# A change to a kernel

A Trainium2 kernel in raw Bass. Each change is traced through the code before it is run; then its result is given, and at the end why.

## The reference

~~~python
import numpy as np
import jax
import jax.numpy as jnp
def _softmax(x, axis=-1):
    return jax.nn.softmax(x, axis=axis)
def _gelu(x):
    return jax.nn.gelu(x, approximate=True)
def _silu(x):
    return jax.nn.silu(x)
def _sigmoid(x):
    return jax.nn.sigmoid(x)
def _layernorm(x, axis=-1, eps=1e-05):
    m = jnp.mean(x, axis=axis, keepdims=True)
    v = jnp.var(x, axis=axis, keepdims=True)
    return (x - m) / jnp.sqrt(v + eps)
def _scatter_add(tgt, idx, src, axis=0):
    return tgt.at[idx].add(src)
def _segment_sum(src, seg, n):
    return jax.ops.segment_sum(src, seg, n)
kernel_name = 'mk_prb_d1_jaxref_r8_7efaf9'
def setup_inputs(seed: int=0):
    np.random.seed(seed)
    _w = jnp.asarray
    def _L0_attn_setup():
        import jax, jax.numpy as jnp
        import numpy as np
        import math
        N_HEADS = 16
        FACTOR = 5
        key = jax.random.key(seed)
        ks = jax.random.split(key, 9)
        B, T, D = (2, 256, 128)
        s = D ** (-0.5)
        return {'x': jax.random.normal(ks[0], (B, T, D), dtype=jnp.float32), 'Wq': jax.random.normal(ks[1], (D, D), dtype=jnp.float32) * s, 'bq': jnp.zeros((D,), dtype=jnp.float32), 'Wk': jax.random.normal(ks[2], (D, D), dtype=jnp.float32) * s, 'bk': jnp.zeros((D,), dtype=jnp.float32), 'Wv': jax.random.normal(ks[3], (D, D), dtype=jnp.float32) * s, 'bv': jnp.zeros((D,), dtype=jnp.float32), 'Wo': jax.random.normal(ks[4], (D, D), dtype=jnp.float32) * s, 'bo': jnp.zeros((D,), dtype=jnp.float32)}
    _L0_attn_in = _L0_attn_setup()
    def _L0_ffn_setup():
        import jax, jax.numpy as jnp
        import numpy as np
        import math
        MAX_NORM = 0.95
        CURVATURE = 1.0
        TOP_K = 2
        EPS = 1e-07
        def _project_to_ball(x):
            norm = jnp.clip(jnp.linalg.norm(x, axis=-1, keepdims=True), EPS, None)
            scale = jnp.where(norm > MAX_NORM, MAX_NORM / norm, jnp.ones_like(norm))
            return x * scale
        key = jax.random.key(seed)
        ks = jax.random.split(key, 8)
        B, N, D, E, F = (2, 256, 128, 8, 512)
        x = jax.random.normal(ks[0], (B, N, D), dtype=jnp.float32)
        c = jax.random.normal(ks[1], (E, D), dtype=jnp.float32)
        centroids = c / jnp.linalg.norm(c, axis=-1, keepdims=True) * 0.5
        Wp = jax.random.normal(ks[2], (D, D), dtype=jnp.float32) * 0.02
        bp = jnp.zeros((D,), dtype=jnp.float32)
        W1 = jax.random.normal(ks[3], (E, D, F), dtype=jnp.float32) * 0.02
        b1 = jnp.zeros((E, F), dtype=jnp.float32)
        W2 = jax.random.normal(ks[4], (E, F, D), dtype=jnp.float32) * 0.02
        b2 = jnp.zeros((E, D), dtype=jnp.float32)
        return {'x': x, 'centroids': centroids, 'Wp': Wp, 'bp': bp, 'W1': W1, 'b1': b1, 'W2': W2, 'b2': b2}
    _L0_ffn_in = _L0_ffn_setup()
    _d = {'L0_attn_x': _L0_attn_in['x'], 'L0_attn_Wq': _L0_attn_in['Wq'], 'L0_attn_bq': _L0_attn_in['bq'], 'L0_attn_Wk': _L0_attn_in['Wk'], 'L0_attn_bk': _L0_attn_in['bk'], 'L0_attn_Wv': _L0_attn_in['Wv'], 'L0_attn_bv': _L0_attn_in['bv'], 'L0_attn_Wo': _L0_attn_in['Wo'], 'L0_attn_bo': _L0_attn_in['bo'], 'L0_ffn_centroids': _L0_ffn_in['centroids'], 'L0_ffn_Wp': _L0_ffn_in['Wp'], 'L0_ffn_bp': _L0_ffn_in['bp'], 'L0_ffn_W1': _L0_ffn_in['W1'], 'L0_ffn_b1': _L0_ffn_in['b1'], 'L0_ffn_W2': _L0_ffn_in['W2'], 'L0_ffn_b2': _L0_ffn_in['b2']}
    _x0 = _d['L0_attn_x']
    _d['L0_attn_x'] = jax.random.normal(jax.random.fold_in(jax.random.key(seed), 1), (32, 256, 128), dtype=_x0.dtype)
    del _x0
    return _d
def reference(L0_attn_x, L0_attn_Wq, L0_attn_bq, L0_attn_Wk, L0_attn_bk, L0_attn_Wv, L0_attn_bv, L0_attn_Wo, L0_attn_bo, L0_ffn_centroids, L0_ffn_Wp, L0_ffn_bp, L0_ffn_W1, L0_ffn_b1, L0_ffn_W2, L0_ffn_b2):
    def _L0_attn_ref(x, Wq, bq, Wk, bk, Wv, bv, Wo, bo):
        import jax, jax.numpy as jnp
        import numpy as np
        import math
        N_HEADS = 16
        FACTOR = 5
        B, T, D = x.shape
        H = N_HEADS
        Hd = D // H
        scale = Hd ** (-0.5)
        def proj(W, b):
            return (x @ W + b).reshape(B, T, H, Hd).transpose(0, 2, 1, 3)
        q = proj(Wq, bq)
        k = proj(Wk, bk)
        v = proj(Wv, bv)
        q_norm = jnp.sum(jnp.abs(q), axis=-1)
        u = min(int(FACTOR * math.log(T)), T)
        _, index = jax.lax.top_k(q_norm, u)
        scores = jnp.einsum('bhqd,bhkd->bhqk', q, k) * scale
        causal = jnp.tril(jnp.ones((T, T), dtype=bool))
        scores = jnp.where(causal, scores, -jnp.inf)
        sel_scores = jnp.take_along_axis(scores, index[..., None], axis=2)
        sel_attn = jax.nn.softmax(sel_scores, axis=-1)
        sel_out = jnp.einsum('bhut,bhtd->bhud', sel_attn, v)
        attn_output = jnp.zeros_like(q)
        bI = jnp.arange(B)[:, None, None]
        hI = jnp.arange(H)[None, :, None]
        attn_output = attn_output.at[bI, hI, index].set(sel_out)
        out = attn_output.transpose(0, 2, 1, 3).reshape(B, T, D)
        return out @ Wo + bo
    def _L0_ffn_ref(x, centroids, Wp, bp, W1, b1, W2, b2):
        import jax, jax.numpy as jnp
        import numpy as np
        import math
        MAX_NORM = 0.95
        CURVATURE = 1.0
        TOP_K = 2
        EPS = 1e-07
        def _project_to_ball(x):
            norm = jnp.clip(jnp.linalg.norm(x, axis=-1, keepdims=True), EPS, None)
            scale = jnp.where(norm > MAX_NORM, MAX_NORM / norm, jnp.ones_like(norm))
            return x * scale
        B, N, D = x.shape
        E = centroids.shape[0]
        x_hyper = _project_to_ball(x @ Wp + bp)
        c_proj = _project_to_ball(centroids)
        x_norm_sq = jnp.sum(x_hyper * x_hyper, axis=-1)
        c_norm_sq = jnp.sum(c_proj * c_proj, axis=-1)
        x_norm_sq = jnp.clip(x_norm_sq, None, 0.99)
        c_norm_sq = jnp.clip(c_norm_sq, None, 0.99)
        dot = jnp.einsum('bnd,ed->bne', x_hyper, c_proj)
        diff_sq = jnp.maximum(x_norm_sq[..., None] + c_norm_sq - 2.0 * dot, 0.0)
        denom = (1.0 - x_norm_sq)[..., None] * (1.0 - c_norm_sq) + EPS
        arg = jnp.clip(1.0 + 2.0 * diff_sq / denom, 1.0 + EPS, None)
        dist = jnp.arccosh(arg)
        routing_logits = -dist / math.sqrt(CURVATURE)
        top_v, top_i = jax.lax.top_k(routing_logits, TOP_K)
        top_w = jax.nn.softmax(top_v, axis=-1)
        comb = jnp.sum(jax.nn.one_hot(top_i, E, dtype=x.dtype) * top_w[..., None], axis=2)
        h = jax.nn.gelu(jnp.einsum('bnd,edf->bnef', x, W1) + b1, approximate=False)
        y = jnp.einsum('bnef,efd->bned', h, W2) + b2
        out = jnp.einsum('bne,bned->bnd', comb, y)
        return out
    x = L0_attn_x
    xn = _layernorm(x, axis=-1)
    x = x + _L0_attn_ref(xn, L0_attn_Wq, L0_attn_bq, L0_attn_Wk, L0_attn_bk, L0_attn_Wv, L0_attn_bv, L0_attn_Wo, L0_attn_bo) + _L0_ffn_ref(xn, L0_ffn_centroids, L0_ffn_Wp, L0_ffn_bp, L0_ffn_W1, L0_ffn_b1, L0_ffn_W2, L0_ffn_b2)
    return x
_drawn_inputs = setup_inputs
def setup_inputs(seed=0):
    import zlib
    import numpy as np
    out = dict(_drawn_inputs(seed))
    spreads = {'L0_attn_bq': (0.0, 0.1),
     'L0_attn_bk': (0.0, 0.8),
     'L0_attn_bv': (0.0, 0.1),
     'L0_attn_bo': (0.0, 0.1),
     'L0_ffn_bp': (0.0, 0.1),
     'L0_ffn_b1': (0.0, 0.451),
     'L0_ffn_b2': (0.0, 0.1)}
    factors = {}
    for name, (base, spread) in spreads.items():
        noise = np.random.default_rng([zlib.crc32(name.encode()), seed]).standard_normal(out[name].shape)
        drawn = base * np.exp(spread * noise) if base else spread * noise
        out[name] = jnp.asarray(drawn.astype(out[name].dtype))
    for name, factor in factors.items():
        out[name] = (out[name] * factor).astype(out[name].dtype)
    return out
~~~

## The kernel

This version passes the check below. Parts that the changes do not touch are left out, as marked.

~~~python
import concourse.bass as bass
from concourse import mybir
from contextlib import ExitStack
import math
F32 = mybir.dt.float32
F32R = mybir.dt.float32r
BF16 = mybir.dt.bfloat16
I32 = mybir.dt.int32
U32 = mybir.dt.uint32
ALU = mybir.AluOpType
ACT = mybir.ActivationFunctionType
AX = mybir.AxisListType
P = 128
B, T, D = 32, 256, 128
H, HD = 16, 8
TOP_Q = min(int(5 * math.log(T)), T)
E, F = 8, 512
LN_EPS, EPS, MAX_NORM, MAX_SQ = 1e-5, 1e-7, 0.95, 0.99
TC = T // P
NT = B * TC
NTOK = B * T
# ... lines 22 to 28 left out
SPANS = ((0, 9), (9, 19), (19, B))
SN = SPANS[-1][0] * TC
TILE = 256
FULL = NTOK // TILE
LT = FULL + E - 1
LIST = LT * TILE
BW = D + 2
AW = BW + D
NOWHERE = 1 << 20
# ... lines 38 to 40 left out
WSLOTS = 3
SLOT_TILES = LT // WSLOTS
assert LT % WSLOTS == 0
BIG = 1e30
TINY = 1e-30
# ... lines 46 to 53 left out
class Chain:
    def __init__(self, eng, sem):
        self.eng, self.sem, self.n = eng, sem, 0
    def __call__(self, ins):
        self.n += 1
        ins.then_inc(self.sem, 1)
        self.eng.wait_ge(self.sem, self.n)
class Nth:
# ... lines 62 to 75 left out
    def upto(self, lag=0, each=1, part=None, ring=1):
        off = self.off - lag
        within = each if part is None else part + 1
        return self.it * (self.size // ring * each) + (off // ring * each + within)
class Space:
    def __init__(self, nc, stack, stage):
        self.nc, self.stack, self.stage = nc, stack, stage
    def sb(self, name, shape, dt=F32):
        return self.stack.enter_context(self.nc.sbuf_tensor(f"{self.stage}_{name}", shape, dt))
    def ps(self, name, shape, dt=F32):
        return self.stack.enter_context(self.nc.psum_tensor(f"{self.stage}_{name}", shape, dt))
    def sem(self, name):
        return self.stack.enter_context(self.nc.semaphore(f"{self.stage}_{name}"))
def ds(start, size):
    return bass.ds(start, size)
def prepare(nc, k, early, a):
    with ExitStack() as stack:
# ... lines 93 to 112 left out
        loaded, consts, chain_v, chain_g = s.sem("loaded"), s.sem("consts"), s.sem("chain_v"), s.sem("chain_g")
        cn_ready, cscale_ready, cproj_ready = s.sem("cn_ready"), s.sem("cscale_ready"), s.sem("cproj_ready")
        tposed, t_copied, products, parts_ready, parts_moved = (s.sem(n) for n in (
# ... lines 116 to 141 left out
        def _(g):
            chain = Chain(g, chain_g)
# ... lines 144 to 156 left out
            g.iota(k.tile_start[:, :], pattern=[[TILE, LT]], base=0, channel_multiplier=0,
                   allow_small_or_imprecise_dtypes=True)
            g.iota(k.meta[:, :, 1, 0], pattern=[[P, NT]], base=0, channel_multiplier=1,
# ... lines 160 to 170 stand in the diff
            g.affine_select(out=k.ident[:, :], in_=k.ident[:, :], compare_op=ALU.not_equal, fill=1.0,
                            base=0, pattern=[[-1, P]], channel_multiplier=1)
            g.affine_select(out=k.minus_rest[:, :], in_=k.minus_rest[:, :], compare_op=ALU.is_ge, fill=0.0,
                            base=0, pattern=[[-1, P]], channel_multiplier=1)
            chain(g.affine_select(out=head_mask[:, :, :, :], in_=head_mask[:, :, :, :], compare_op=ALU.is_ge, fill=0.0,
                                  base=0, pattern=[[-HD * HG, NG], [-HD, HG], [0, TOP_Q]], channel_multiplier=1))
            chain(g.affine_select(out=head_mask[:, :, :, :], in_=head_mask[:, :, :, :], compare_op=ALU.is_ge, fill=0.0,
                                  base=HD - 1, pattern=[[HD * HG, NG], [HD, HG], [0, TOP_Q]], channel_multiplier=-1))
            g.tensor_tensor(pair_mask[:, :, :], head_mask[:, 0:2, :, :].rearrange("p g j r -> p g (j r)"),
                            head_mask[:, 2:4, :, :].rearrange("p g j r -> p g (j r)"), ALU.add).then_inc(consts, 1)
# ... lines 181 to 183 left out
        def _(v):
            chain = Chain(v, chain_v)
            v.wait_ge(loaded, 16 * len(loads))
            chain(v.tensor_tensor(cent_sq[:, :], cent[:, :], cent[:, :], ALU.mult))
            chain(v.tensor_reduce(cn[:, 0:1], cent_sq[:, :], AX.X, ALU.add))
            v.tensor_scalar(cn[:, 1:2], cn[:, 0:1], EPS * EPS, None, ALU.max).then_inc(cn_ready, 1)
            v.wait_ge(cscale_ready, 1)
            chain(v.tensor_scalar(cn[:, 3:4], cn[:, 2:3], MAX_NORM, 1.0, ALU.mult, ALU.min))
            v.tensor_scalar(cent_sq[:, :], cent[:, :], cn[:, 3:4], None, ALU.mult).then_inc(cproj_ready, 1)
# ... lines 193 to 197 left out
            chain(v.tensor_copy(c_t[:, :], ps_ct[:, :]))
            v.tensor_tensor(c_tsq[:, :], c_t[:, :], c_t[:, :], ALU.mult).then_inc(t_copied, 1)
# ... lines 200 to 202 left out
            chain(v.tensor_copy(row[:, G0:X0], ps_m[0:1, 2, :]))
            chain(v.tensor_copy(parts[:, 0, :], row[:, :]))
            chain(v.tensor_tensor(rest[:, :], row[:, :], parts[:, 0, :], ALU.subtract))
            chain(v.tensor_copy(parts[:, 1, :], rest[:, :]))
            chain(v.tensor_tensor(rest[:, :], rest[:, :], parts[:, 1, :], ALU.subtract))
            v.tensor_copy(parts[:, 2, :], rest[:, :]).then_inc(parts_ready, 1)
            v.wait_ge(consts, 1)
            chain(v.tensor_tensor(k.own_mask[:, :], pair_mask[:, 0, :], pair_mask[:, 1, :], ALU.add))
            v.tensor_scalar(k.q_mask[:, :], k.own_mask[:, :], SCALE, None, ALU.mult)
# ... lines 212 to 223 left out
class Early:
    def __init__(self, nc, s, a):
        self.x_in = s.sb("x_in", [P, 2, 2, TC, D])
        self.x_loaded = [s.sem(f"x_loaded{i}") for i in range(2)]
        self.x_d = a["x"].rearrange("(w b) (c p) d -> p w (b c) d", p=P, b=2)
    def load(self, eng, pair):
# ... lines 230 to 235 stand in the diff
    GN = max(e - b for b, e in SPANS) * TC
    with ExitStack() as stack:
        s = Space(nc, stack, "project")
# ... lines 239 to 243 left out
        roots = s.sb("roots", [P, B + LAG, 2, TC])
# ... lines 245 to 250 left out
        norm_sq = s.sb("norm_sq", [P, NT])
# ... lines 252 to 267 left out
        a_plus = s.sb("a_plus", [P, 2, NT])
        pick = s.sb("pick", [P, 2, NT])
        hot = s.sb("hot", [P, 2, NT, E], BF16)
        spot = s.sb("spot", [P, 2, E, NT])
        own_spot = s.sb("own_spot", [P, 2, E, NT])
        run = s.sb("run", [P, 2, E, NT])
        steps_up = s.sb("steps_up", [P, 2, E, NT])
# ... lines 275 to 285 left out
        xn_stored, w_loaded, w_stored = ([s.sem(f"{n}{i}") for i in range(2)] for n in ("xn_stored", "w_loaded", "w_stored"))
        (bias_stored, w_hi_made, w_made, stats_made, aggregated, var_ready, rstd_ready, xn_made, x_tposed, xt_copied,
         projected, kept) = (s.sem(n) for n in (
            "bias_stored", "w_hi_made", "w_made", "stats_made", "aggregated", "var_ready", "rstd_ready", "xn_made",
            "x_tposed", "xt_copied", "projected", "kept"))
        (shift_made, squared, summed, qn_tposed, qn_copied, topped, idx_stored, idx_loaded, idx_tposed, measured, chosen, ranked,
         place_links, rad_links, rad_made, root_made, last_made) = (s.sem(n) for n in (
# ... lines 293 to 309 left out
        def phase(b, lag):
            return (b.n - lag) // GB, (b.n - lag) % GB
        def own(g):
# ... lines 313 to 325 stand in the diff
            return ap.unsqueeze(1).to_broadcast([P, n, E])
        @block.sync
        def _(sp):
# ... lines 329 to 340 left out
            def store_idx(g):
                sp.wait_ge(topped, (g + 1) * (RANKS + 1))
                sp.dma_start(idx_of[:, g, :], idx_f[:, g, :]).then_inc(idx_stored, 16)
# ... lines 344 to 352 stand in the diff
                i = w.mod(2)
                sp.wait_ge(xn_made, w.upto(each=2))
                sp.dma_start(xn_d[:, ds(w.n, 1), :, :].rearrange("p w c d -> p (w c) d"),
                             xn[:, 2 * i:2 * i + 2, :, :].rearrange("p b c d -> p (b c) d")).then_inc(xn_stored[i], 16)
                if w.plus(2).exists:
                    early.load(sp, w.plus(2))
                if w.after(1):
                    store_w(w.plus(-1))
# ... lines 361 to 371 stand in the diff
                if g >= 0 and at == 3:
                    load_idx(g)
            for off in range(B // 2):
# ... lines 375 to 377 left out
            load_idx(2)
            store_idx(3)
# ... lines 380 to 387 stand in the diff
                sp.wait_ge(w_stored[i], 16 * (B // 4))
        @block.gpsimd
        def _(g_):
            def root(n):
# ... lines 392 to 396 left out
                g_.tensor_tensor(roots[:, n, first_col:last_col, :].rearrange("p a c -> p (a c)"),
                                 squares[:, n, first_col:last_col, :].rearrange("p a c -> p (a c)"),
                                 k.pow_mhalf[:, 0:(last_col - first_col) * TC], ALU.pow).then_inc(rstd_ready, 1)
                if n < B:
# ... lines 401 to 403 left out
                    g_.tensor_tensor(shift[:, n % XR, :], minus_mean[:, n % XR, :], roots[:, n, 0, :], ALU.mult
                                     ).then_inc(shift_made, 1)
            link = Chain(g_, measured)
            def measure(g, part):
                i, n, (b0, b1) = g % 2, width(g), SPANS[g]
                if part == 0:
                    g_.wait_ge(rstd_ready, b1 + LAG)
                    link(g_.tensor_scalar(xs[:, 0:n].rearrange("p (b c) -> p b c", c=TC), roots[:, b0 + LAG:b1 + LAG, 1, :],
                                          MAX_NORM, 1.0, ALU.mult, ALU.min))
                    link(g_.tensor_tensor(xsq[:, 0:n], xs[:, 0:n], xs[:, 0:n], ALU.mult))
                if part == 1:
                    link(g_.tensor_tensor(xsq[:, 0:n], xsq[:, 0:n], norm_sq[:, own(g)], ALU.mult))
                    link(g_.tensor_scalar(xsq[:, 0:n], xsq[:, 0:n], MAX_SQ, None, ALU.min))
                    link(g_.tensor_scalar(omx[:, 0:n], xsq[:, 0:n], -1.0, 1.0, ALU.mult, ALU.add))
                if part == 2:
                    if g >= 2:
                        g_.wait_ge(chosen, (g - 1) * CHOICES)
                    link(g_.tensor_tensor(diff[:, i, 0:n, :], over_experts(xsq[:, 0:n]), over_tokens(k.cent_sq[:, :], n), ALU.add))
                    link(g_.tensor_scalar(xs2[:, 0:n], xs[:, 0:n], -2.0, None, ALU.mult))
                if part == 3:
                    link(g_.tensor_tensor(prod[:, 0:n, :], k.qvg[:, own(g), G0:X0], over_experts(xs2[:, 0:n]), ALU.mult))
                    link(g_.tensor_tensor(diff[:, i, 0:n, :], diff[:, i, 0:n, :], prod[:, 0:n, :], ALU.add))
                if part == 4:
                    link(g_.tensor_scalar(diff[:, i, 0:n, :], diff[:, i, 0:n, :], 0.0, 2.0, ALU.max, ALU.mult))
                if part == 5:
                    link(g_.tensor_tensor(denom[:, i, 0:n, :], over_experts(omx[:, 0:n]), over_tokens(omc[:, :], n), ALU.mult))
                    link(g_.tensor_scalar(denom[:, i, 0:n, :], denom[:, i, 0:n, :], EPS, None, ALU.add))
            link(g_.tensor_scalar(omc[:, :], k.cent_sq[:, :], -1.0, 1.0, ALU.mult, ALU.add))
            for j in range(3):
                root(j)
            def step(b):
                root(b.n + 3)
# ... lines 436 to 447 left out
            root(B + 3)
            root(B + 4)
            for part in range(6):
                measure(len(SPANS) - 1, part)
            g_.wait_ge(rad_made, 1)
            g_.tensor_tensor(k.root[:, :, 0:SN], k.rad[:, :, 0:SN], k.pow_half[:, 0:2 * SN].rearrange("p (s n) -> p s n", s=2),
# ... lines 454 to 456 left out
        def _(v):
            def moments(b, between, after):
# ... lines 459 to 472 left out
                v.tensor_scalar(minus_mean[:, x, :], mv[:, x, :, 0], -1.0, None, ALU.mult)
                v.tensor_scalar(squares[:, b.n, 0, :], mv[:, x, :, 1], LN_EPS, None, ALU.add).then_inc(var_ready, 1)
            def sums(b):
# ... lines 476 to 478 left out
                v.tensor_reduce(q_norm[:, :, ds(b.n, 1), :].rearrange("p c b h -> p (c b) h"),
                                k.q_of(b).rearrange("p c (h d) -> p c h d", d=HD), AX.X, ALU.add, apply_absolute_value=True
                                ).then_inc(summed, 1)
            def rank(g, n):
# ... lines 483 to 489 left out
                elif n % 3 == 1:
# ... lines 491 to 559 left out
            def radicand(n0, n1):
# ... lines 561 to 563 left out
                v.tensor_tensor(k.rad[:, :, own_n], k.rad[:, :, own_n], a_plus[:, :, own_n], ALU.mult).then_inc(rad_made, 1)
# ... lines 565 to 573 left out
            chain = Chain(v, place_links)
# ... lines 575 to 587 left out
            v.tensor_scalar(k.last_tile[:, :, :], k.last_tile[:, :, :], 0, None, ALU.max).then_inc(last_made, 1)
# ... lines 589 to 592 left out
            for j in range(2):
                last = v.tensor_tensor(spot[:, j, :, :].rearrange("p e n -> p (e n)"),
                                       run[:, j, :, :].rearrange("p e n -> p (e n)"), ps_rank[j], ALU.add)
            chain(last)
            for j in range(2):
                last = v.tensor_tensor(own_spot[:, j, :, :], spot[:, j, :, :], hot[:, j, :, :].rearrange("p n e -> p e n"), ALU.mult)
            chain(last)
            for j in range(2):
                last = v.tensor_reduce(pick[:, j, :], own_spot[:, j, :, :].rearrange("p e n -> p n e"), AX.X, ALU.add)
            chain(last)
            v.tensor_copy(k.place[:, :, :], pick[:, :, :].rearrange("p s n -> p n s"))
            v.tensor_copy(k.meta[:, :, 0, 0], pick[:, 1, :])
            v.wait_ge(idx_tposed, 1)
            chain(v.tensor_copy(k.idx_col[:, :], ps_idx[0:SL, :]))
            v.tensor_scalar(k.minus_idx[:, :], k.idx_col[:, :], -1.0, None, ALU.mult)
        @block.tensor
        def _(pe):
# ... lines 610 to 643 left out
            for spans, columns in ((len(SPANS) - 1, slice(0, SN)), (len(SPANS), slice(SN, NT))):
# ... lines 645 to 655 left out
        def _(act):
# ... lines 657 to 667 left out
            def norm(b):
# ... lines 669 to 673 left out
                for c in range(TC):
                    last = act.activation(xn[:, x, c, :], x_in[:, x // 2, x % 2, c, :], ACT.Identity,
                                          bias=shift[:, x, c:c + 1], scale=roots[:, b.n, 0, c:c + 1])
# ... lines 677 to 680 left out
            def step(b):
# ... lines 682 to 696 left out
                act.activation(k.qvg[:, ds(b.n * TC, TC), :], ps_pr[i][:, :, 0:KEEP], ACT.Copy)
                act.activation(k.k_t[:, ds(b.n * T, T)], ps_k[i][:, :], ACT.Identity, bias=k.b_cols[:, 0:1])
                for c in range(TC):
                    last = act.activation(sq[:, i, c, :], ps_pr[i][:, c, X0:NP], ACT.Square,
                                          accum_out=norm_sq[:, ds(b.n * TC + c, 1)])
                last.then_inc(kept, 1)
            batches(step)
            copy_sums(QB - 1)
# ... lines 705 to 712 stand in the diff
        self.w = s.sb("w", [P, WSLOTS, WM], F32R)
        self.w_d = k.w_dram[:, :].rearrange("(e p) m -> p e m", p=P)
        self.w1_loaded, self.w2_loaded = ([s.sem(f"{n}{i}") for i in range(WSLOTS)] for n in ("w1_loaded", "w2_loaded"))
    def load_up(self, eng, i, e):
        eng.dma_start(self.w[:, i, 0:2 * F].bitcast(F32), self.w_d[:, ds(e, 1), 0:2 * F].rearrange("p e m -> p (e m)")
                      ).then_inc(self.w1_loaded[i], 16)
    def load_down(self, eng, i, e):
        eng.dma_start(self.w[:, i, 2 * F:WM].bitcast(F32), self.w_d[:, ds(e, 1), 2 * F:WM].rearrange("p e m -> p (e m)")
                      ).then_inc(self.w2_loaded[i], 16)
    def load_first(self, eng, i):
        e = eng.value_load(self.k.tile_expert[:, i, 1:2], min_val=0, max_val=E - 1)
        self.load_up(eng, i, e)
        self.load_down(eng, i, e)
def attend(nc, k, slots, a):
    RX, RA, RB, LEAD = 4, 5, 6, 5
    with ExitStack() as stack:
# ... lines 729 to 743 left out
        started = s.sb("started", [1, 2, LT, E])
        n_started = s.sb("n_started", [1, 2, LT])
        u = s.sb("u", [P, 2, NT])
        usum = s.sb("usum", [P, NT])
        row_a = s.sb("row_a", [P, RA, TC, AW])
        row_b = s.sb("row_b", [P, RB, TC, BW])
# ... lines 750 to 757 left out
        idx_loaded = [s.sem(f"idx_loaded{i}") for i in range(2)]
        x_loaded = [s.sem(f"x_loaded{i}") for i in range(RX)]
        a_loaded, a_sent = ([s.sem(f"{n}{i}") for i in range(RA)] for n in ("a_loaded", "a_sent"))
        b_loaded, b_sent = ([s.sem(f"{n}{i}") for i in range(RB)] for n in ("b_loaded", "b_sent"))
        (pick_made, q_gathered, q_masked, scored, maxed, exped, p_tposed,
         p_copied, valued, o_masked, o_turned, sel_made, placed, at_copied, out_made, based, back_made,
         inverted, a_meta, b_meta, weights_made, tables_made, tile_links, apart_made, back_too) = (s.sem(n) for n in (
            "pick_made", "q_gathered", "q_masked", "scored", "maxed",
            "exped", "p_tposed", "p_copied", "valued", "o_masked", "o_turned", "sel_made", "placed", "at_copied",
            "out_made", "based", "back_made", "inverted", "a_meta", "b_meta", "weights_made", "tables_made", "tile_links", "apart_made",
# ... lines 768 to 783 left out
        def _(sp):
            def load_x(b):
# ... lines 786 to 788 left out
                sp.dma_start(x_in[:, i, :, :], x_d[:, ds(b.n, 1), :, :].rearrange("p b c d -> p (b c) d")
                             ).then_inc(x_loaded[i], 16)
            def load_idx(b):
# ... lines 792 to 794 left out
                sp.dma_start(idx_row[:, i, :], idx_d[ds(b.n, 1), :].to_broadcast([P, NS])).then_inc(idx_loaded[i], 16)
            def load_a(b):
# ... lines 797 to 799 left out
                sp.dma_start(row_a[:, i, :, 0:D], xn_d[:, ds(b.n, 1), :, :].rearrange("p b c d -> p (b c) d")
                             ).then_inc(a_loaded[i], 16)
            def load_b(b):
                i = b.n % RB
                if b.after(RB):
# ... lines 805 to 814 stand in the diff
            load_b(first)
            load_b(first.plus(1))
            load_x(first.plus(1))
            load_b(first.plus(2))
            load_idx(first.plus(2))
            for n in range(3, RB):
                load_b(first.plus(n))
# ... lines 822 to 827 stand in the diff
                if b.plus(2).exists:
                    load_x(b.plus(2))
# ... lines 830 to 837 stand in the diff
                slots.load_first(sp, j)
        @block.gpsimd
        def _(g):
            def scatter_a(b):
# ... lines 842 to 844 left out
                for c in range(TC):
                    g.indirect_dma_start(out=k.rows_a_dram[:, :], in_=row_a[:, i, c, :], in_offset=None,
                                         out_offset=bass.IndirectOffsetOnAxis(ap=k.place[:, n + c, 0:1], axis=0)
                                         ).then_inc(a_sent[i], 16)
            def scatter_b(b):
                i, n = b.n % RB, b.n * TC
                g.wait_ge(b_loaded[i], 16 * (b.n // RB + 1))
                g.wait_ge(b_meta, b.upto())
                for c in range(TC):
# ... lines 854 to 863 stand in the diff
            batches(step)
            for n in range(B - LEAD, B):
                scatter_a(first.plus(n))
            for i in range(RA):
# ... lines 868 to 874 stand in the diff
                i = b.mod(2)
                if c == 0:
                    v.wait_ge(idx_loaded[i], b.upto(each=16, ring=2))
# ... lines 878 to 883 left out
            def mask_q(b):
# ... lines 885 to 888 left out
                v.tensor_tensor(q_sel[:, i, :], ps_q, k.q_mask[:, :], ALU.mult).then_inc(q_masked, 1)
            def maxes(b):
# ... lines 891 to 894 left out
                for half in range(2):
                    v.tensor_reduce(minus_max[:, i, 2 * half:2 * half + 2], ps_s[:, 2 * half:2 * half + 2, :], AX.X, ALU.max,
                                    negate=True).then_inc(maxed, 1)
            def mask_o(b):
# ... lines 899 to 902 left out
                v.tensor_tensor(o_t[:, i, :], ps_ot, k.own_mask[:, :], ALU.mult).then_inc(o_masked, 1)
            def back(b):
# ... lines 905 to 907 left out
                for g in range(2):
                    last = v.tensor_scalar(place_back[:, i, g, :], k.token_row[0:SL, :], k.idx_col[:, ds(b.n * NG + g, 1)],
                                           None, ALU.is_equal)
                last.then_inc(back_made, 1)
            def normalise(b):
# ... lines 913 to 917 left out
                v.tensor_tensor(sel[:, i, :].rearrange("p (g w) -> p g w", g=NG), ps_o2.rearrange("p (g w) -> p g w", g=NG),
                                rden[:, i, :].unsqueeze(2).to_broadcast([SL, NG, HG * HD]), ALU.mult).then_inc(sel_made, 1)
            def base(b):
# ... lines 921 to 925 left out
                v.tensor_tensor(row_a[:, i, :, BW:AW], ps_out.rearrange("p (c d) -> p c d", d=D), x_in[:, b.n % RX, :, :], ALU.add
                                ).then_inc(based, 1)
            def meta_a(b):
                v.tensor_copy(row_a[:, b.n % RA, :, D:BW], k.meta[:, b.n * TC:(b.n + 1) * TC, 0, :]).then_inc(a_meta, 1)
            def meta_b(b):
# ... lines 931 to 933 left out
                v.tensor_copy(row_b[:, i, :, D:BW], k.meta[:, b.n * TC:(b.n + 1) * TC, 1, :]).then_inc(b_meta, 1)
            tile_link = Chain(v, tile_links)
            def weights(n0, n1):
                own = slice(n0, n1)
                tile_link(v.tensor_tensor(u[:, :, own], k.root[:, :, own], k.arg[:, :, own], ALU.add))
                tile_link(v.reciprocal(u[:, :, own], u[:, :, own]))
                tile_link(v.tensor_tensor(usum[:, own], u[:, 0, own], u[:, 1, own], ALU.add))
                tile_link(v.reciprocal(usum[:, own], usum[:, own]))
# ... lines 942 to 965 stand in the diff
            meta_b(first.plus(1))
            for j in range(2):
# ... lines 968 to 976 left out
            def step(b):
# ... lines 978 to 987 left out
                v.reciprocal(rden[:, b.mod(2), :], den[:, b.mod(2), :]).then_inc(inverted, 1)
                normalise(b)
# ... lines 990 to 1000 stand in the diff
                    meta_b(b.plus(LEAD))
            batches(step)
# ... lines 1003 to 1005 left out
        def _(act):
            def back(b):
# ... lines 1008 to 1010 left out
                for n in range(2):
                    last = act.activation(apart[:, n, :], k.token_row[0:SL, :], ACT.Abs,
                                          bias=k.minus_idx[:, ds(b.n * NG + 2 + n, 1)])
# ... lines 1014 to 1016 left out
            def exps(b, half):
                i = b.mod(2)
                act.wait_ge(maxed, b.upto(each=2, part=half))
# ... lines 1020 to 1032 left out
            def turned(b, half):
                i = b.mod(2)
                act.wait_ge(p_tposed, b.upto(each=2, part=half))
# ... lines 1036 to 1054 left out
        def _(pe):
# ... lines 1056 to 1069 left out
            def scores(b):
                i = b.mod(2)
                for g in range(NG):
                    if b.after(1) and g % 2 == 0:
                        pe.wait_ge(exped, b.upto(lag=1, each=2, part=g // 2))
# ... lines 1075 to 1081 left out
            def turn(b, half):
                i = b.mod(2)
                pe.wait_ge(exped, b.upto(each=2, part=half))
                if b.after(1):
                    pe.wait_ge(p_copied, b.upto(lag=1, each=2, part=half))
# ... lines 1087 to 1147 left out
def experts(nc, k, slots, out):
    N = 2 * LT
    RING, PR, YT, YR, WR = 10, 4, 6, 8, WSLOTS
    with ExitStack() as stack:
# ... lines 1152 to 1170 left out
        rows_loaded = [s.sem(f"rows_loaded{i}") for i in range(RING)]
        partial_loaded = [s.sem(f"partial_loaded{i}") for i in range(PR)]
        scattered = [s.sem(f"scattered{i}") for i in range(YR)]
        x_tposed, x_hi_made, x_made, upped, gelued, h_hi_made, h_made, downed, y_made, y_tposed, y_copied = (s.sem(n) for n in (
# ... lines 1175 to 1178 left out
        partial_d = k.partial_dram[:, :].rearrange("(t p h) d -> t p (h d)", p=P, h=2)
# ... lines 1180 to 1308 left out
        def _(act):
            for j in range(N):
                i, n = j % 2, j % WR
                act.wait_ge(w2_loaded[n], 16 * (j // WR + 1))
                for half in range(2):
                    part = slice(2 * half, 2 * half + 2)
# ... lines 1315 to 1323 left out
                    act.activation(h_hi[:, i, part, :], h[:, i, part, :], ACT.Copy).then_inc(h_hi_made, 1)
        @block.vector
        def _(v):
# ... lines 1327 to 1334 left out
            def h_low(j):
                i = j % 2
                for half in range(2):
                    part = slice(2 * half, 2 * half + 2)
# ... lines 1339 to 1341 left out
                    v.tensor_tensor(h_lo[:, i, part, :], h[:, i, part, :], h_hi[:, i, part, :].bitcast(F32),
                                    ALU.subtract).then_inc(h_made, 1)
            def y_add(j):
# ... lines 1345 to 1349 left out
                v.tensor_scalar(y_t[:, j % YT, :], ps_y[:, :], bias[:, n, FC:FC + 1], None, ALU.add).then_inc(y_made, 1)
            def y_copy(j):
                r, own = j % YR, rows_of(j)
# ... lines 1353 to 1355 left out
                v.tensor_copy(dest[:, r, :], own[:, :, D])
                if second(j):
                    v.wait_ge(partial_loaded[j % PR], 16 * len(range(j, LT - 1, -PR)))
                for h_ in range(2):
                    before = partial[:, j % PR, h_, :] if second(j) else own[:, h_, BW:AW]
                    last = v.scalar_tensor_tensor(y_rows[:, r, h_, :], ps_r[:, h_, :], own[:, h_, D + 1:BW], before, ALU.mult, ALU.add)
# ... lines 1362 to 1374 left out
class Kept:
    def __init__(self, nc, s):
# ... lines 1377 to 1388 left out
        self.expert_id = s.sb("expert_id", [P, E])
        self.tile_start = s.sb("tile_start", [1, LT])
# ... lines 1391 to 1399 stand in the diff
        self.qvg = s.sb("qvg", [P, NT, KEEP])
        self.k_t = s.sb("k_t", [P, B * T])
        self.place = s.sb("place", [P, NT, 2], U32)
        self.tile_expert = s.sb("tile_expert", [1, WSLOTS, 2 * SLOT_TILES + 1], I32)
        self.arg = s.sb("arg", [P, 2, NT])
        self.rad = s.sb("rad", [P, 2, NT])
        self.root = s.sb("root", [P, 2, NT])
        self.starts = s.sb("starts", [P, 2, E])
# ... lines 1408 to 1414 stand in the diff
        self.rows_b_dram = nc.dram_tensor("rows_b_scratch", (LIST, BW), F32).ap()
        self.w_dram = nc.dram_tensor("w_scratch", (E * P, WM), F32).ap()
        self.idx_dram = nc.dram_tensor("idx_scratch", (B * H, TOP_Q), F32).ap()
    def q_of(self, b):
        return self.qvg[:, ds(b.n * TC, TC), 0:D]
# ... lines 1420 to 1432 left out
def kernel(**inputs):
# ... lines 1434 to 1438 left out
    for name in _INS:
        x = _np.ascontiguousarray(inputs[name])
        arrays[f"in_{name}"] = x
        args[name.split("_")[-1]] = nc.dram_tensor(f"in_{name}", x.shape, mybir.dt.from_np(x.dtype), kind="ExternalInput").ap()
# ... lines 1443 to 1446 left out
~~~

## The check

Each version is built for the chip and then run in the instruction-level simulator with its race detector on. The run must end, and the outputs must be finite and agree with the reference within bounds. A version can fail by a data race, a semaphore race, a deadlock, NaN or inf, wrong values, a read of memory that it has not written, or a refusal by the build. The simulator fills memory that was never written with NaN and refuses most reads of bytes that still belong to an earlier tile.

## Change 1, to the kernel above

~~~diff
--- before.py
+++ after.py
@@ -160,11 +160,9 @@
                    allow_small_or_imprecise_dtypes=True)
             g.iota(k.token_in_batch[:, :], pattern=[[P, TC]], base=0, channel_multiplier=1,
                    allow_small_or_imprecise_dtypes=True)
-            for unused in (k.unused_a, k.unused_b):
-                g.memset(unused[:, :, 0:D], 0.0)
-                g.memset(unused[:, :, D + 1:], 0.0)
-                last = g.memset(unused[:, :, D:D + 1], float(NOWHERE))
-            chain(last)
+            g.memset(k.unused[:, :, 0:D], 0.0)
+            g.memset(k.unused[:, :, D + 1:], 0.0)
+            chain(g.memset(k.unused[:, :, D:D + 1], float(NOWHERE)))
             g.tensor_copy(k.token_row[:, :], ramp_i[:, :])
             g.affine_select(out=k.later[:, :], in_=k.later[:, :], compare_op=ALU.is_ge, fill=0.0,
                             base=-1, pattern=[[1, T]], channel_multiplier=-1)
@@ -230,6 +228,12 @@
         i = pair.mod(2)
         eng.dma_start(self.x_in[:, i, :, :, :].rearrange("p b c d -> p (b c) d"),
                       self.x_d[:, ds(pair.n, 1), :, :].rearrange("p w c d -> p (w c) d")).then_inc(self.x_loaded[i], 16)
+def init_last(eng, k, j, experts_):
+    list_d, inited = ((k.rows_a_dram, k.a_inited), (k.rows_b_dram, k.b_inited))[j]
+    tiles_d = list_d[:, 0:BW].rearrange("(t p h) c -> t p h c", p=P, h=2)
+    for e in experts_:
+        t = eng.value_load(k.last_tile[:, j, e:e + 1], min_val=0, max_val=LT - 1)
+        eng.dma_start(tiles_d[ds(t, 1), :, :, :].rearrange("t p h c -> (t p) h c"), k.unused[:, :, :]).then_inc(inited, 16)
 def project(nc, k, early, a):
     XR = 4
     RANKS, CHOICES, LAG = 11, 14, 5
@@ -313,13 +317,6 @@
             return slice(SPANS[g][0] * TC, SPANS[g][1] * TC)
         def width(g):
             return (SPANS[g][1] - SPANS[g][0]) * TC
-        def init_last(eng, j, experts_):
-            list_d, unused, inited = ((k.rows_a_dram, k.unused_a, k.a_inited), (k.rows_b_dram, k.unused_b, k.b_inited))[j]
-            tiles_d = list_d[:, :].rearrange("(t p h) c -> t p (h c)", p=P, h=2)
-            for e in experts_:
-                t = eng.value_load(k.last_tile[:, j, e:e + 1], min_val=0, max_val=LT - 1)
-                eng.dma_start(tiles_d[ds(t, 1), :, :].rearrange("t p c -> (t p) c"),
-                              unused[:, :, :].rearrange("p h c -> p (h c)")).then_inc(inited, 16)
         def over_experts(ap):
             return ap.unsqueeze(2).to_broadcast([P, ap.shape[1], E])
         def over_tokens(ap, n):
@@ -344,9 +341,10 @@
             def load_idx(g):
                 sp.wait_ge(idx_stored, 16 * (g + 1))
                 sp.dma_start(idx_rows[g * 32:(g + 1) * 32, :], idx_quads[g * 32:(g + 1) * 32, :]).then_inc(idx_loaded, 16)
-            def init_rest(list_d, tile, inited):
-                sp.dma_start(list_d[NTOK:LIST, :].rearrange("(t p h) c -> p t (h c)", p=P, h=2),
-                             tile.unsqueeze(1).to_broadcast([P, LT - FULL, tile.shape[1]])).then_inc(inited, 16)
+            def init_rest(list_d, inited):
+                for t in range(FULL, LT):
+                    sp.dma_start(list_d[t * TILE:(t + 1) * TILE, 0:BW].rearrange("(p h) c -> p h c", h=2), k.unused[:, :, :]
+                                 ).then_inc(inited, 16)
             sp.dma_start(k.w_dram[:, 4 * F:WM].rearrange("(e p) m -> p e m", p=P), k.expert_bias[:, :, :]).then_inc(bias_stored, 16)
             load_w(pair_of(first))
             def step(w):
@@ -361,11 +359,9 @@
                 if w.plus(1).exists:
                     load_w(w.plus(1))
                 if w.n == 5:
-                    init_rest(k.rows_b_dram, k.unused_b[:, :, :].rearrange("p h c -> p (h c)"), k.b_inited)
+                    init_rest(k.rows_b_dram, k.b_inited)
                 if w.n == 7:
-                    init_rest(k.rows_a_dram, k.unused_a[:, :, :].rearrange("p h c -> p (h c)"), k.a_inited)
-                if w.n == 9:
-                    init_rest(k.partial_dram, k.zero_rows, k.partial_inited)
+                    init_rest(k.rows_a_dram, k.a_inited)
                 g, at = w.n // 4 - 2, w.n % 4
                 if g >= 0 and at == 2:
                     store_idx(g)
@@ -380,8 +376,7 @@
             load_idx(3)
             sp.wait_ge(idx_loaded, 64)
             sp.wait_ge(last_made, 1)
-            init_last(sp, 1, range(0, E // 2))
-            init_last(sp, 0, range(0, E // 2))
+            init_last(sp, k, 1, range(0, E // 2))
             sp.wait_ge(bias_stored, 16)
             for i in range(2):
                 sp.wait_ge(xn_stored[i], 16 * (B // 4))
@@ -705,8 +700,7 @@
             act.wait_ge(rad_made, 2)
             act.activation(k.root[:, :, SN:NT], k.rad[:, :, SN:NT], ACT.Sqrt)
             act.wait_ge(last_made, 1)
-            init_last(act, 1, range(E // 2, E))
-            init_last(act, 0, range(E // 2, E))
+            init_last(act, k, 1, range(E // 2, E))
 class Slots:
     def __init__(self, nc, k, s):
         self.k = k
@@ -805,10 +799,6 @@
                     sp.wait_ge(b_sent[i], 32 * (b.n // RB))
                 sp.dma_start(row_b[:, i, :, 0:D], xn_d[:, ds(b.n, 1), :, :].rearrange("p b c d -> p (b c) d")
                              ).then_inc(b_loaded[i], 16)
-            def init_partial(e):
-                partial_d = k.partial_dram[:, :].rearrange("(t p h) d -> t p (h d)", p=P, h=2)
-                t = sp.value_load(k.last_tile[:, 1, e:e + 1], min_val=0, max_val=LT - 1)
-                sp.dma_start(partial_d[ds(t, 1), :, :].rearrange("t p c -> (t p) c"), k.zero_rows).then_inc(k.partial_inited, 16)
             load_idx(first)
             load_idx(first.plus(1))
             load_x(first)
@@ -822,6 +812,7 @@
             for n in range(2):
                 load_a(first.plus(n))
             load_idx(first.plus(3))
+            init_last(sp, k, 0, range(0, E // 2))
             def step(b):
                 if b.plus(4).exists:
                     load_idx(b.plus(4))
@@ -830,8 +821,8 @@
                     load_a(b.plus(2))
                 if b.n > 0 and b.plus(LEAD).exists:
                     load_b(b.plus(LEAD))
-                if b.n < E:
-                    init_partial(b.n)
+                if b.n == 0:
+                    init_last(sp, k, 0, range(E // 2, E))
             batches(step)
             sp.wait_ge(tables_made, 1)
             for j in range(WSLOTS):
@@ -854,10 +845,10 @@
                     g.indirect_dma_start(out=k.rows_b_dram[:, :], in_=row_b[:, i, c, :], in_offset=None,
                                          out_offset=bass.IndirectOffsetOnAxis(ap=k.place[:, n + c, 1:2], axis=0)
                                          ).then_inc(b_sent[i], 16)
-            g.wait_ge(k.b_inited, 16 * (E + 1))
+            g.wait_ge(k.b_inited, 16 * (E + LT - FULL))
             def step(b):
                 if b.n == LEAD:
-                    g.wait_ge(k.a_inited, 16 * (E + 1))
+                    g.wait_ge(k.a_inited, 16 * (E + LT - FULL))
                 scatter_b(b)
                 if b.plus(-LEAD).exists:
                     scatter_a(b.plus(-LEAD))
@@ -868,7 +859,6 @@
                 g.wait_ge(a_sent[i], 32 * len(range(i, B, RA)))
             for i in range(RB):
                 g.wait_ge(b_sent[i], 32 * len(range(i, B, RB)))
-            g.wait_ge(k.partial_inited, 16 * (E + 1))
         @block.vector
         def _(v):
             def select(b, c):
@@ -942,24 +932,38 @@
                 for j in range(2):
                     last = v.tensor_tensor(k.meta[:, own, j, 1], u[:, j, own], usum[:, own], ALU.mult)
                 last.then_inc(weights_made, 1)
-            def tables():
-                for j in range(2):
-                    last = v.tensor_tensor(started[:, j, :, :], k.tile_start[:, :].unsqueeze(2).to_broadcast([1, LT, E]),
-                                           k.starts[0:1, j, :].unsqueeze(1).to_broadcast([1, LT, E]), ALU.is_ge)
-                tile_link(last)
-                tile_link(v.tensor_reduce(n_started[:, :, :], started[:, :, :, :], AX.X, ALU.add))
-                v.memset(k.tile_expert[:, :, 0:1], -1)
-                for j in range(2):
-                    last = v.tensor_scalar(k.tile_expert[:, :, 1 + j * SLOT_TILES:1 + (j + 1) * SLOT_TILES],
-                                           n_started[:, j, :].rearrange("o (w m) -> o w m", w=WSLOTS), -1.0, None, ALU.add)
-                last.then_inc(tables_made, 1)
-            def roots():
+            def tables(part):
+                if part < 2:
+                    last = v.tensor_tensor(started[:, part, :, :], k.tile_start[:, :].unsqueeze(2).to_broadcast([1, LT, E]),
+                                           k.starts[0:1, part, :].unsqueeze(1).to_broadcast([1, LT, E]), ALU.is_ge)
+                    if part == 1:
+                        tile_link(last)
+                elif part == 2:
+                    tile_link(v.tensor_reduce(n_started[:, :, :], started[:, :, :, :], AX.X, ALU.add))
+                else:
+                    v.memset(k.tile_expert[:, :, 0:1], -1)
+                    for j in range(2):
+                        last = v.tensor_scalar(k.tile_expert[:, :, 1 + j * SLOT_TILES:1 + (j + 1) * SLOT_TILES],
+                                               n_started[:, j, :].rearrange("o (w m) -> o w m", w=WSLOTS), -1.0, None, ALU.add)
+                    last.then_inc(tables_made, 1)
+            def late_weights(part):
                 own = slice(SN, NT)
-                tile_link(v.tensor_scalar(u[:, :, own], k.root[:, :, own], TINY, None, ALU.max))
-                tile_link(v.reciprocal(u[:, :, own], u[:, :, own]))
-                tile_link(v.tensor_tensor(u[:, :, own], u[:, :, own], k.rad[:, :, own], ALU.mult))
-                tile_link(v.tensor_tensor(u[:, :, own], u[:, :, own], k.root[:, :, own], ALU.add))
-                tile_link(v.tensor_scalar(k.root[:, :, own], u[:, :, own], 0.5, None, ALU.mult))
+                if part == 0:
+                    tile_link(v.tensor_scalar(u[:, :, own], k.root[:, :, own], TINY, None, ALU.max))
+                    tile_link(v.reciprocal(u[:, :, own], u[:, :, own]))
+                elif part == 1:
+                    tile_link(v.tensor_tensor(u[:, :, own], u[:, :, own], k.rad[:, :, own], ALU.mult))
+                    tile_link(v.tensor_tensor(u[:, :, own], u[:, :, own], k.root[:, :, own], ALU.add))
+                elif part == 2:
+                    tile_link(v.scalar_tensor_tensor(u[:, :, own], u[:, :, own], 0.5, k.arg[:, :, own], ALU.mult, ALU.add))
+                    tile_link(v.reciprocal(u[:, :, own], u[:, :, own]))
+                elif part == 3:
+                    tile_link(v.tensor_tensor(usum[:, own], u[:, 0, own], u[:, 1, own], ALU.add))
+                    tile_link(v.reciprocal(usum[:, own], usum[:, own]))
+                else:
+                    for j in range(2):
+                        last = v.tensor_tensor(k.meta[:, own, j, 1], u[:, j, own], usum[:, own], ALU.mult)
+                    last.then_inc(weights_made, 1)
             weights(0, SN)
             v.wait_ge(weights_made, 1)
             meta_b(first)
@@ -990,11 +994,10 @@
                 if b.plus(3).exists:
                     select(b.plus(3), 0)
                     select(b.plus(3), 1)
-                if b.n == 3:
-                    roots()
-                    weights(SN, NT)
-                if b.n == 6:
-                    tables()
+                if 5 <= b.n < 10:
+                    late_weights(b.n - 5)
+                if 16 <= b.n < 20:
+                    tables(b.n - 16)
                 if b.plus(LEAD).n == SN // TC:
                     v.wait_ge(weights_made, 2)
                 if b.n > 0 and b.plus(LEAD).exists:
@@ -1391,9 +1394,7 @@
         self.meta = s.sb("meta", [P, NT, 2, 2])
         self.token_in_batch = s.sb("token_in_batch", [P, TC])
         self.token_row = s.sb("token_row", [P, T])
-        self.unused_a = s.sb("unused_a", [P, 2, AW])
-        self.unused_b = s.sb("unused_b", [P, 2, BW])
-        self.zero_rows = self.unused_a[:, :, :].rearrange("p h c -> p (h c)")[:, D + 1:3 * D + 1]
+        self.unused = s.sb("unused", [P, 2, BW])
         self.pow_mhalf = s.sb("pow_mhalf", [P, NT])
         self.pow_half = s.sb("pow_half", [P, 2 * NT])
         self.cent_sq = s.sb("cent_sq", [P, E])
@@ -1408,7 +1409,7 @@
         self.last_tile = s.sb("last_tile", [1, 2, E], I32)
         self.idx_col = s.sb("idx_col", [SL, P])
         self.minus_idx = s.sb("minus_idx", [SL, P])
-        self.a_inited, self.b_inited, self.partial_inited = s.sem("a_inited"), s.sem("b_inited"), s.sem("partial_inited")
+        self.a_inited, self.b_inited = s.sem("a_inited"), s.sem("b_inited")
         self.xn_dram = nc.dram_tensor("xn_scratch", (NTOK, D), F32).ap()
         self.partial_dram = nc.dram_tensor("partial_scratch", (LIST, D), F32).ap()
         self.rows_a_dram = nc.dram_tensor("rows_a_scratch", (LIST, AW), F32).ap()
~~~

### Trace

1. The hunks, in order.
 - prepare: `k.unused_a` and `k.unused_b` become one `k.unused` [P, 2, BW], with three memsets and one `chain`.
 - New module function `init_last(eng, k, j, experts_)`, writing `list_d[:, 0:BW]`. The nested one in project goes.
 - `init_rest` writes one DMA per tile for t in FULL..LT-1, columns 0:BW. The call on `k.partial_dram` goes.
 - End of project: sp and act initialise list 1 only.
 - attend: `init_partial` goes. List 0's `init_last` runs before the batches and in step 0.
 - gpsimd waits become `16 * (E + LT - FULL)`, and the wait on `k.partial_inited` goes.
 - `tables` and `roots`/`weights` are cut into parts over steps 16-19 and 5-9.
 - Kept: `zero_rows`, `unused_a`, `unused_b` and `partial_inited` go.

2. Sizes. NTOK = 32*256 = 8192, so FULL = 32, LT = 32 + 7 = 39 and LIST = 9984. D = 128 gives BW = 130 and AW = 258. SN = 19... the last SPANS entry is (19, B), so `SPANS[-1][0] * TC` = 38 and SN // TC = 19.

3. New tile `k.unused`. The memsets cover columns 0:128, 129 and 128, which is all 130 in both halves. `chain` waits on the last of them. Its readers are DMAs on sp from w.n = 5 and later, as the old tiles' readers were. The space shrinks by 258*2*4 = 2064 bytes per partition.

4. Operands of the new DMAs. For list 0, `list_d[:, 0:BW]` viewed as "t p h c" has row step 258 and run 130. `tiles_d[ds(t, 1)]` merged to "(t p) h c" has shape [128, 2, 130], the shape of `k.unused[:, :, :]`. On the SBUF side dim 0 alone carries partitions. `init_rest` for t = 32 writes rows 8192..8447 and for t = 38 rows 9728..9983. Shapes agree.

5. Counts. `b_inited`: 7 DMAs from `init_rest`, 4 from sp and 4 from act, 15 in all. The wait is 16*(8 + 39 - 32) = 240 = 16*15. `a_inited`: 7 in project, 4 before attend's batches, 4 in step 0, again 240. Each wait needs the full total, so no subset of increments can meet it.

6. Can the moved list 0 initialisation stall gpsimd? At b.n = 5 gpsimd waits for `a_inited`. On sp the last four DMAs are issued in step 0, before step 1's `load_b(6)`, which waits for `b_sent[0]` of batch 0. That scatter needs only `b_inited`, which project's DMAs complete, and its meta. In step 0, `load_a(2)` is below RA = 5. No printed line closes a cycle. `last_tile` is safe for sp, which passed `sp.wait_ge(last_made, 1)` in project.

7. Late weights. The old order was roots: u = max(root, TINY), 1/u, times rad, plus root, root = 0.5*u; then u = root + arg. The new part 2 forms 0.5*u + arg in one `scalar_tensor_tensor`, the same argument order as in `y_add`'s neighbour `y_copy`. Values agree. Part 4 at step 9 brings `weights_made` to 2. The wait for 2 comes at b.n + 5 = 19, so b.n = 14. `meta_b` for batches up to 18 reads only columns that `weights(0, SN)` made. Each dependent op waits through `tile_link`, which the Trainium skill asks for on VectorE, whose pipeline drain does not make a same-engine read-after-write safe.

8. Tables. Steps 16, 17, 18 and 19 run parts 0-3. Part 0 has no link, but part 1's link waits for a later instruction of VectorE's strict FIFO, as the old pair did, and two steps pass before the reduce. `tables_made` rises once at step 19, and sp waits for it after the batches. That terminates.

9. Removed writers. Who now writes `partial_dram`? Before, `init_rest` wrote rows 8192..9983 and `init_partial` wrote each expert's last tile with zeros. Both are gone. What remains is experts' own scatter of list A results. Its destination comes from `v.tensor_copy(dest[:, r, :], own[:, :, D])`, and for a real token column D is `k.meta[:, :, 0, 0]`, the token's place in list B (`pick[:, 1, :]`). Filler rows carry NOWHERE = 1048576 there, beyond 9984 rows. So at most 8192 distinct rows of 9984 are written. At least 1792 rows of `partial_dram` have no writer.

10. Are those rows read? `partial_d` views `partial_dram` in whole tiles "(t p h) d", and `y_copy` waits `partial_loaded[j % PR]`. The load itself is among the lines left out. But the printed arithmetic takes `partial[:, j % PR, h_, :]` over all 128 partitions and both halves, for each second-pass tile; with 39 tiles that is 9984 rows. If the load is whole, as the tile view and counts suggest, at least 1792 rows come from DRAM bytes never written.

11. The same question for list A. `init_rest` and `init_last` stop at column BW, so columns 130:258 of filler rows in `rows_a_dram` are written only by `scatter_a`, which reaches real tokens' rows. First-pass `y_copy` takes `own[:, h_, BW:AW]` over every partition and half of the tile as `before`. Filler rows' 128 base values therefore have no writer. Here the fault arrives earlier, in the first pass over list A.

12. Does the destination save it? The scatter drops row NOWHERE if its bound check (left out) does so, and the transposes see only columns 0:D, still zero. Thus outputs would stay right: ps_r * weight + NaN lands only in filler rows of `y_rows`. But the read has already happened, and the simulator fills unwritten memory with NaN. The check forbids a read of memory not written, whether or not the result is kept.

13. Ranking. Steps 3 to 8 show no fault. Step 11 is met first: the load of a list A tile with filler rows, or the add over `own[:, h_, BW:AW]`, on every schedule. Step 10 repeats it on `partial_dram`. The symptom would be NaN on the way, and its cause is the never-written DRAM. The forecast is a failure through a read of unwritten memory, with NaN as the neighbouring label. What could overturn it is a check that looks only at the outputs, since the NaN rows appear to be discarded.

Verdict before the run: it reads memory that it has not written, or goes out of bounds (chance of passing: 30 in 100).

### Result

The version produced NaN or inf.

~~~text
NonfiniteError: rows_a_scratch has 31104 nan elements, 47.093023255813954%
~~~

## Trying a fix

Step 11 found it: 66048 elements are one 256-by-258 tile, and 31104 are 243 filler rows times 128 unwritten columns, BW:AW. Step 10 names the same gap in `partial_dram`. Both initialisations must reach full width; one AW-wide `k.unused` can supply all three lists.

~~~diff
--- before.py
+++ after.py
@@ -230,9 +230,11 @@
                       self.x_d[:, ds(pair.n, 1), :, :].rearrange("p w c d -> p (w c) d")).then_inc(self.x_loaded[i], 16)
 def init_last(eng, k, j, experts_):
-    list_d, inited = ((k.rows_a_dram, k.a_inited), (k.rows_b_dram, k.b_inited))[j]
-    tiles_d = list_d[:, 0:BW].rearrange("(t p h) c -> t p h c", p=P, h=2)
+    list_d, unused, inited = ((k.rows_a_dram, k.unused[:, :, :], k.a_inited),
+                              (k.rows_b_dram, k.unused[:, :, 0:BW], k.b_inited),
+                              (k.partial_dram, k.unused[:, :, BW:AW], k.partial_inited))[j]
+    tiles_d = list_d[:, :].rearrange("(t p h) c -> t p h c", p=P, h=2)
     for e in experts_:
-        t = eng.value_load(k.last_tile[:, j, e:e + 1], min_val=0, max_val=LT - 1)
-        eng.dma_start(tiles_d[ds(t, 1), :, :, :].rearrange("t p h c -> (t p) h c"), k.unused[:, :, :]).then_inc(inited, 16)
+        t = eng.value_load(k.last_tile[:, min(j, 1), e:e + 1], min_val=0, max_val=LT - 1)
+        eng.dma_start(tiles_d[ds(t, 1), :, :, :].rearrange("t p h c -> (t p) h c"), unused).then_inc(inited, 16)
 def project(nc, k, early, a):
     XR = 4
@@ -342,7 +344,7 @@
                 sp.wait_ge(idx_stored, 16 * (g + 1))
                 sp.dma_start(idx_rows[g * 32:(g + 1) * 32, :], idx_quads[g * 32:(g + 1) * 32, :]).then_inc(idx_loaded, 16)
-            def init_rest(list_d, inited):
+            def init_rest(list_d, unused, inited):
                 for t in range(FULL, LT):
-                    sp.dma_start(list_d[t * TILE:(t + 1) * TILE, 0:BW].rearrange("(p h) c -> p h c", h=2), k.unused[:, :, :]
+                    sp.dma_start(list_d[t * TILE:(t + 1) * TILE, :].rearrange("(p h) c -> p h c", h=2), unused
                                  ).then_inc(inited, 16)
             sp.dma_start(k.w_dram[:, 4 * F:WM].rearrange("(e p) m -> p e m", p=P), k.expert_bias[:, :, :]).then_inc(bias_stored, 16)
@@ -360,7 +362,9 @@
                     load_w(w.plus(1))
                 if w.n == 5:
-                    init_rest(k.rows_b_dram, k.b_inited)
+                    init_rest(k.rows_b_dram, k.unused[:, :, 0:BW], k.b_inited)
                 if w.n == 7:
-                    init_rest(k.rows_a_dram, k.a_inited)
+                    init_rest(k.rows_a_dram, k.unused[:, :, :], k.a_inited)
+                if w.n == 9:
+                    init_rest(k.partial_dram, k.unused[:, :, BW:AW], k.partial_inited)
                 g, at = w.n // 4 - 2, w.n % 4
                 if g >= 0 and at == 2:
@@ -824,4 +828,6 @@
                 if b.n == 0:
                     init_last(sp, k, 0, range(E // 2, E))
+                if b.n < E:
+                    init_last(sp, k, 2, range(b.n, b.n + 1))
             batches(step)
             sp.wait_ge(tables_made, 1)
@@ -860,4 +866,5 @@
             for i in range(RB):
                 g.wait_ge(b_sent[i], 32 * len(range(i, B, RB)))
+            g.wait_ge(k.partial_inited, 16 * (E + LT - FULL))
         @block.vector
         def _(v):
@@ -1395,5 +1402,5 @@
         self.token_in_batch = s.sb("token_in_batch", [P, TC])
         self.token_row = s.sb("token_row", [P, T])
-        self.unused = s.sb("unused", [P, 2, BW])
+        self.unused = s.sb("unused", [P, 2, AW])
         self.pow_mhalf = s.sb("pow_mhalf", [P, NT])
         self.pow_half = s.sb("pow_half", [P, 2 * NT])
@@ -1410,5 +1417,5 @@
         self.idx_col = s.sb("idx_col", [SL, P])
         self.minus_idx = s.sb("minus_idx", [SL, P])
-        self.a_inited, self.b_inited = s.sem("a_inited"), s.sem("b_inited")
+        self.a_inited, self.b_inited, self.partial_inited = s.sem("a_inited"), s.sem("b_inited"), s.sem("partial_inited")
         self.xn_dram = nc.dram_tensor("xn_scratch", (NTOK, D), F32).ap()
         self.partial_dram = nc.dram_tensor("partial_scratch", (LIST, D), F32).ap()
~~~

The memset from D + 1 onward zeroes columns through AW, so filler rows of list A and `partial_dram` become finite. `k.unused` takes 2064 bytes per partition against 3104 for the two original tiles. Each list gets 7 + 8 DMAs, which meets the wait for 240. The remaining risk is a race or value fault in the moved initialisation or late weights that the first error hid; the original overlap of init writes passed, so success is likely. Chance of passing: 85 in 100.

The patched version passed the check.

The run confirms that full-width padding in list A and a writer for `partial_dram`'s padding clear the check; the patched version was not run on a chip. The fault is cured. Given up are the narrow writes and the removal of the partial initialisation and its wait. "The same gap" is inexact: `partial_dram` lacked whole rows, not columns, and had no initialisation to widen. No run tested its hunks alone.

## Why change 1 failed

The rule comes from the check's own text: memory never written reads as NaN, and a read of it is a failure. The text makes no exception for a result that is discarded.

Before the change, `init_rest` and `init_last` wrote list A's padding from `unused_a`, a tile of the list's full width AW, and `scatter_a` then overwrote whole rows for tokens. `partial_dram` was padded from `zero_rows`, a view of zeros inside `unused_a`.

On a chip (not run) likely only the checker objects. The base enters elementwise through `before`, so stale values stay in filler rows, whose destination is NOWHERE, a row that the kernel before the change relies on too. The handling of that row is left out.

The trace in hindsight. The forecast of failure and its cause were right. Step 13 ranked a report of an unwritten read above NaN; the message is `NonfiniteError`, likely on that same read. Step 11 decided it.

False: step 3, "Its readers are DMAs on sp"; `init_last(act, k, 1, range(E // 2, E))` reads the tile as well. Step 6 is false where it says that batch 0's scatter needs only `b_inited` and its meta: `scatter_b` also waits for `b_loaded[i]`. That load is issued by `load_b(first)` before the batches, so the conclusion stands.

Steps 10 and 12 rested on the left-out load and bound check. Step 11 rested on left-out lines too, the load of a list A tile and `rows_of`; the message, whose elements make up one 256-by-258 tile of `rows_a_scratch`, bears out the whole-tile read. Step 13's doubt about an outputs-only check is settled: scratch is checked. Step 10's second fault, unwritten `partial_dram` rows, was never reached by a run; the patched version writes them through `init_rest` at `w.n == 9` and `init_last(sp, k, 2, range(b.n, b.n + 1))`.

To carry over. When a change shares one padding tile between lists of different row width, narrows the columns that padding writes, or drops an initialisation, check for each padding row that every column that a later read takes still has a writer before that read, even if the result is discarded.
